# A change to a kernel

A Trainium2 kernel in raw Bass. Each change is traced through the code before it is run; then its result is given, and at the end why.

## The inputs

The reference program's inputs, by name, type and shape:

~~~text
x: float32 [2048, 256]
adj: int32 [2048, 2048]
L0_gnn_in_W: float32 [256, 256]
L0_gnn_in_b: float32 [256]
L0_gnn_out_W: float32 [256, 256]
L0_gnn_out_b: float32 [256]
L0_gnn_r_W: float32 [256, 768]
L0_gnn_r_b: float32 [256]
L0_gnn_z_W: float32 [256, 768]
L0_gnn_z_b: float32 [256]
L0_gnn_h_W: float32 [256, 768]
L0_gnn_h_b: float32 [256]
L0_gnn_o1_W: float32 [256, 256]
L0_gnn_o1_b: float32 [256]
L0_gnn_o2_W: float32 [256, 256]
L0_gnn_o2_b: float32 [256]
L1_gnn_w_self: float32 [256, 256]
L1_gnn_w_neigh: float32 [256, 256]
~~~

## The kernel

This version passes the check below. Parts that the changes do not touch are left out, as marked.

~~~python
from contextlib import ExitStack
import concourse.bass as bass
from concourse import mybir
ALU = mybir.AluOpType
ACT = mybir.ActivationFunctionType
AX = mybir.AxisListType
F32 = mybir.dt.float32
F16 = mybir.dt.float16
F8 = mybir.dt.float8e4
I32 = mybir.dt.int32
P = 128
N = 2048
D = 256
STEPS = 5
TILES = N // P
HALF = TILES // 2
CHUNK = 512
CHUNKS = N // CHUNK
PER_CHUNK = CHUNK // P
FT = D // P
# ... lines 21 to 26 left out
STATE_SCALE = 2.0 ** 10
HEAD_SCALE = 2.0 ** 11
# ... lines 29 to 52 left out
           for f in range(FT)]
GROUP0_BANKS = [0, 1, 0, 1, 0, 1, 0, 1, 2, 3, 0, 1, 0, 1, 2, 3]
# ... lines 55 to 61 stand in the diff
DEG_TOP_AT = (8, 8)
COLUMNS = [c * PER_CHUNK + k for c in ORDER for k in range(PER_CHUNK)]
ROWS = [0, 1, 2, 3, 8, 9, 10, 11, 4, 5, 6, 7, 12, 13, 14, 15]
STAGING = 4
HEADS_AT = CHUNKS * STEPS - 2
SCALE_AT = HEADS_AT - 1
RING = [6, 7, 5]
TURN_W_BANKS = [6, 0, 6]
COMBINED_BANKS = [2, 4, 2]
# ... lines 71 to 80 stand in the diff
    ctx = ExitStack()
    with ctx:
# ... lines 83 to 85 left out
        def sem(name):
            return ctx.enter_context(nc.semaphore(name))
# ... lines 88 to 91 left out
        W16 = sb("W16", [P, 2, 3, KT, D], F16)
        work = sb("work", [P, 22528], F16)
        ident = sb("ident", [P, P], F32)
        ident16 = sb("ident16", [P, P], F16)
        ones16 = sb("ones16", [P, P], F16)
        ones32 = sb("ones32", [P, P], F32)
        wmax = sb("wmax", [P, 4], F32)
        wtop = sb("wtop", [P, 5], F32)
        wbound = sb("wbound", [P, 4], F32)
# ... lines 101 to 108 left out
        mv = sb("mv", [P, TILES, 2], F32)
        half_v = sb("half_v", [P, TILES], F32)
        rstd = sb("rstd", [P, TILES], F32)
# ... lines 112 to 120 left out
        s_col = sb("s_col", [P, TILES], F32)
# ... lines 122 to 156 left out
        x1 = late32[:, 4096:8192].rearrange("p (t d) -> p t d", d=D)
        h2 = late32[:, 8192:12288].rearrange("p (t d) -> p t d", d=D)
# ... lines 159 to 170 left out
        shift = half_v
        psum = ctx.enter_context(nc.psum_tensor("psum", [P, 8, CHUNK], F32))
        bank = [psum[:, i, :] for i in range(8)]
# ... lines 174 to 180 left out
        biases_turned = sem("biases_turned")
        biases_ready = sem("biases_ready")
        adj_loaded = [sem(f"adj_loaded{b}") for b in range(STAGING)]
        dve_chain = sem("dve_chain")
        w_maxed = sem("w_maxed")
        w_max_turned = sem("w_max_turned")
        w_top_ready = sem("w_top_ready")
        w_top_spread = sem("w_top_spread")
        sigma_ready = sem("sigma_ready")
# ... lines 190 to 245 left out
        state_new = sem("state_new")
# ... lines 247 to 265 left out
        norm_ready = sem("norm_ready")
        h2t_hi = sem("h2t_hi")
        h2t_split = sem("h2t_split")
# ... lines 269 to 273 left out
        o2_taken = sem("o2_taken")
        h2_ready = sem("h2_ready")
# ... lines 276 to 281 stand in the diff
        out_ready = sem("out_ready")
        stored = sem("stored")
        def chunk_of(c):
            return slice(c * CHUNK, (c + 1) * CHUNK)
        def tile_cols(base, b, e):
            return slice(base + 256 * b + e, base + 256 * b + 256, 2)
# ... lines 288 to 315 left out
        def _(sp):
# ... lines 317 to 326 left out
            for i, it in enumerate(ROWS):
                if i == STAGING:
                    for k, src in enumerate((in_b, out_b)):
                        sp.dma_start(b_all[:, k * D:(k + 1) * D],
                                     src.rearrange("(a d) -> a d", a=1).broadcast_to([P, D])).then_inc(b_all_loaded, 16)
# ... lines 332 to 334 left out
            sp.wait_ge(done["P4"], 4 * (STEPS - 1) - 2)
            for w, src in enumerate((o1_W, w_self, o2_W, w_neigh)):
                sp.dma_start(head_n[w // 2][:, w % 2], src.rearrange("(g p) d -> p g d", p=P)).then_inc(head_loaded, 16)
            sp.dma_start(o2b_all, o2_b.rearrange("(a d) -> a d", a=1).broadcast_to([P, D])).then_inc(xr_loaded, 16)
# ... lines 339 to 341 left out
            for b in range(2 * CHUNKS):
                sp.wait_ge(out_ready, b + 1)
                first = ORDER[b // 2] * CHUNK + (b % 2) * 256
                sp.dma_start(out[first:first + 256, :].rearrange("(p e) d -> p e d", e=2),
                             x1[:, 2 * b:2 * b + 2, :]).then_inc(stored, 16)
            sp.wait_ge(stored, 16 * 2 * CHUNKS)
        @block.gpsimd
        def _(pool):
            nc.gpsimd.memset(ident[:, :], 0.0).then_inc(ident_zeroed, 1)
            nc.gpsimd.memset(ones16[:, :], 1.0)
            nc.gpsimd.memset(ones32[:, :], 1.0).then_inc(ones_ready, 1)
# ... lines 353 to 356 left out
            nc.gpsimd.tensor_copy(ident16[:, :], ident[:, :]).then_inc(ident16_ready, 1)
# ... lines 358 to 363 left out
            def diag_column(n):
                pool.wait_ge(cols_summed, COLUMNS.index(n) + 1)
# ... lines 366 to 371 left out
            def build(kinds):
                p, d = 1, 1
                for k in kinds:
                    for i in range(HALF):
                        piece = [x_piece(d, p, j)[:, i, :] for j in range(7)]
                        if k == T1:
                            pool.wait_ge(sum0_done, 16)
                            ins = nc.gpsimd.tensor_tensor(piece[T1], piece[X12], piece[X11], ALU.subtract, saturate=False)
                        elif k == T3:
                            ins = nc.gpsimd.tensor_tensor(piece[T3], piece[X22], piece[X12], ALU.subtract, saturate=False)
                        elif k == T2:
                            pool.wait_ge(pool_chain, i + 1)
                            ins = nc.gpsimd.tensor_tensor(piece[T2], piece[T3], piece[X11], ALU.add, saturate=False)
                        else:
                            pool.wait_ge(pool_chain, HALF + i + 1)
                            ins = nc.gpsimd.tensor_tensor(piece[T4], piece[X21], piece[T2], ALU.subtract, saturate=False)
# ... lines 388 to 391 left out
            def residuals():
                pool.wait_ge(xr_loaded, 16 * (CHUNKS + 1))
                for t in range(TILES):
                    nc.gpsimd.tensor_tensor(xr[:, t, :], xr[:, t, :], o2b_all, ALU.add).then_inc(xb_ready, 1)
            def add_c22(n):
                pool.wait_ge(u3_kept, n + 1)
                nc.gpsimd.tensor_tensor(scratch[:, 2, :], scratch[:, 2, :], scratch[:, 3, :],
                                        ALU.add).then_inc(c22_added, 1)
# ... lines 400 to 421 left out
        def _(act):
# ... lines 423 to 443 left out
            def combined(q):
                act.wait_ge(sigma_ready, 1)
# ... lines 446 to 450 left out
            def own_weights(q):
                act.wait_ge(own_w_turned, q + 1)
                act.wait_ge(sigma_ready, 1)
                nc.scalar.activation(W16[:, HI, q, 4:6, :].rearrange("p k n -> p (k n)"), bank[OWN_W_BANKS[q]],
                                     ACT.Copy, scale=sigma[:, q:q + 1]).then_inc(own_w_hi, 1)
            def first_norm(first, final):
                act.wait_ge(norms_ready, 1)
                for j in range(first, final):
                    ins = nc.scalar.activation(xs[:, j, :], xs[:, j, :], ACT.Relu, bias=shift0[:, j:j + 1],
                                               scale=rstd0[:, j:j + 1])
                ins.then_inc(h0_scaled, 1)
            def take_biases():
                act.wait_ge(biases_turned, 1)
                nc.scalar.activation(biases[:, :], bank[1][:, 0:4 * FT], ACT.Copy).then_inc(biases_ready, 1)
            def first_left(i):
# ... lines 466 to 470 left out
                nc.scalar.activation(Lp[:, HI, piece, :, :], xs[:, HALF * h:HALF * h + HALF, f * P:(f + 1) * P],
                                     ACT.Relu).then_inc(first_hi, 1)
# ... lines 473 to 476 left out
            def sum_column(n):
                act.wait_ge(cols_folded, COLUMNS.index(n) + 1)
# ... lines 479 to 485 left out
            def split_uv0(i):
# ... lines 487 to 496 left out
                nc.scalar.activation(uv[:, 4 * q + 2 * d + f, HI, :], src, ACT.Copy,
                                     scale=u_scale[:, 0:1]).then_inc(uv0_hi, 1)
# ... lines 499 to 511 left out
            def split_uv(t, p, d, c):
# ... lines 513 to 528 left out
                nc.scalar.activation(uv[:, 4 * q + 2 * d + f, HI, :], src, ACT.Copy,
                                     scale=u_scale[:, 0:1]).then_inc(uv_hi[c], 1)
            def split_state(K):
                t, pos = divmod(K, CHUNKS)
                for f in range(FT):
# ... lines 534 to 537 left out
                    else:
                        act.wait_ge(state_new, FT * (K - CHUNKS) + f + 1)
                    nc.scalar.activation(s_own[:, HI, f, :], state_t[:, f, chunk_of(ORDER[pos])], ACT.Copy,
                                         scale=k_scale[:, 0:1]).then_inc(s_hi, 1)
            def switch_on(K, n):
# ... lines 543 to 546 left out
                if q == Z and K >= 1:
                    act.wait_ge(state_new, FT * (K - 1) + m + 1)
                dst = zt[:, m, :] if q == Z else b
                nc.scalar.activation(dst, b, ACT.Tanh if q == H else ACT.Sigmoid,
                                     bias=gate_b[:, u:u + 1], scale=inv[:, q:q + 1]).then_inc(gate_on, 1)
            def split_rs(K, f):
# ... lines 553 to 555 left out
                nc.scalar.activation(s_reset[:, HI, f, :], gate_bank(K % CHUNKS, f), ACT.Copy,
                                     scale=k_scale[:, 0:1]).then_inc(rs_hi, 1)
# ... lines 558 to 567 left out
            def split_left(t, i):
                h, piece = LEFTS[i]
                if piece in COMBS:
                    act.wait_ge(comb_dve, 8 * t + 4 * h + COMBS.index(piece) + 1)
                else:
                    act.wait_ge(turned, NB * t + BASES.index((h, piece)) + 1)
# ... lines 574 to 578 left out
                nc.scalar.activation(Lp[:, HI, piece, 4 * h:4 * h + 4, :], left_source(i), ACT.Copy,
                                     scale=STATE_SCALE).then_inc(left_hi, 1)
            def split_final(c):
                act.wait_ge(state_new, FT * (CHUNKS * (STEPS - 1) + c + 1))
                nc.scalar.activation(fin[:, c, HI, :, :], state_t[:, :, chunk_of(ORDER[c])], ACT.Copy,
                                     scale=HEAD_SCALE).then_inc(final_hi, 1)
            def turned_heads():
                act.wait_ge(head_scaled, 1)
                for w in (O1, SELF):
                    act.wait_ge(head_turned, w + 1)
                    nc.scalar.activation(head_t[:, HI, w, :, :], bank[w].rearrange("p (k d) -> p k d", k=FT),
                                         ACT.Copy, scale=head_scale[:, w:w + 1]).then_inc(head_hi, 1)
# ... lines 591 to 597 left out
            def hidden_on(c):
                for g, b in enumerate(TH_BANKS[c]):
# ... lines 600 to 605 stand in the diff
                first_half = pos == 2 and t < STEPS - 1
                second_half = pos == 3 and t < STEPS - 1
                if first_half and t >= 1:
                    copy_base(t, 3)
                    split_left(t, 2)
# ... lines 611 to 618 stand in the diff
                        copy_base(t, 3)
                        split_left(t, 1)
                    else:
# ... lines 622 to 630 stand in the diff
                        split_left(t, 2)
# ... lines 632 to 634 left out
                elif second_half:
# ... lines 636 to 641 stand in the diff
                    copy_base(t, 5)
# ... lines 643 to 649 stand in the diff
                    if t == 0:
                        split_left(t, 5)
                    split_left(t, 6)
                elif K == HEADS_AT:
# ... lines 654 to 659 stand in the diff
                copy_base(t, 7)
# ... lines 661 to 731 left out
            for t in range(1, STEPS):
# ... lines 733 to 751 left out
                for d in range(2):
# ... lines 753 to 755 left out
                    if d == 1 and t < STEPS - 1:
# ... lines 757 to 763 left out
                chunk(CHUNKS * t + 2)
# ... lines 765 to 779 stand in the diff
                    nc.scalar.activation(h2t[:, HI, f, chunk_of(c)], bank[b], ACT.Copy,
                                         scale=HEAD_SCALE).then_inc(h2t_hi, 1)
            def park(c):
                for b in range(2 * c, 2 * c + 2):
                    act.wait_ge(self_summed, b + 1)
# ... lines 785 to 793 stand in the diff
            normalise(2)
            normalise(3)
# ... lines 796 to 801 left out
        def _(dve):
            chain = [0]
            def link(ins):
                chain[0] += 1
                ins.then_inc(dve_chain, 1)
                dve.wait_ge(dve_chain, chain[0])
            def inverse_root(sl):
                nc.vector.tensor_scalar(half_v[:, sl], mv[:, sl, 1], EPS, -0.5, ALU.add, ALU.mult)
                link(nc.vector.tensor_scalar(tmp[:, sl], mv[:, sl, 1], EPS, None, ALU.add))
                link(nc.vector.tensor_scalar(rstd[:, sl].bitcast(I32), tmp[:, sl].bitcast(I32), 1, None,
                                             ALU.logical_shift_right))
                link(nc.vector.tensor_scalar(rstd[:, sl].bitcast(I32), rstd[:, sl].bitcast(I32), -1.0,
                                             float(RSQRT_GUESS), ALU.mult, ALU.add))
                for _ in range(3):
                    link(nc.vector.tensor_tensor(tmp[:, sl], rstd[:, sl], rstd[:, sl], ALU.mult))
                    link(nc.vector.tensor_tensor(tmp[:, sl], tmp[:, sl], half_v[:, sl], ALU.mult))
                    link(nc.vector.scalar_tensor_tensor(rstd[:, sl], tmp[:, sl], 1.5, rstd[:, sl],
                                                        ALU.add, ALU.mult))
# ... lines 820 to 837 left out
            def low_combined(q):
                dve.wait_ge(wc_hi, q + 1)
                for h in range(2):
                    ins = nc.vector.scalar_tensor_tensor(W16[:, LO, q, 2 * h:2 * h + 2, :].rearrange("p k n -> p (k n)"),
# ... lines 842 to 851 left out
            def bias_term(q):
                c = c_gate[:, 2 * q:2 * q + 2, :].rearrange("p m s -> p (m s)")
                for m in range(FT):
                    ins = nc.vector.tensor_tensor(b_prod[:, m, :], wst[q][:, m, 0:2 * D], b_all, ALU.mult)
# ... lines 856 to 858 left out
            def first_low(i):
                f, h, piece = FIRST_LEFT[i]
                dve.wait_ge(first_hi, (1, 3, 2, 4)[i])
                nc.vector.scalar_tensor_tensor(Lp[:, LO, piece, :, :],
                                               xs[:, HALF * h:HALF * h + HALF, f * P:(f + 1) * P], 0.0,
                                               Lp[:, HI, piece, :, :], ALU.max, ALU.subtract).then_inc(first_split, 1)
# ... lines 865 to 872 left out
            def take_adj(i):
                it = ROWS[i]
                I, b, e = it // HALF, (it // 2) % 4, it % 2
                dve.wait_ge(adj_turned, i + 1)
                first = 256 * (b % 2) + e
                nc.vector.tensor_copy(
                    Xu16[:, b // 2, 2 * I:2 * I + 2, :, first:first + 255:2].rearrange("p h b n -> p (h b) n"),
                    bank[RING[i % 3]].bitcast(F16).rearrange("p (k n) -> p k n", n=P)).then_inc(adj_t_ready, 1)
            def normalise0(c):
                for j in range(4 * c, 4 * c + 4):
                    ins = nc.vector.tensor_scalar(xs[:, j, :], xs[:, j, :], mv[:, j, 0:1], rstd0[:, j:j + 1],
                                                  ALU.subtract, ALU.mult)
                ins.then_inc(h0_dve, 1)
            def fold_columns(n):
                nc.vector.tensor_tensor(folded[:, n, :].bitcast(F8).rearrange("p (q n) -> p q n", q=2),
                                        column_tile(n, 0), column_tile(n, 1), ALU.add,
                                        saturate=False).then_inc(cols_folded, 1)
            dve.wait_ge(in_w_loaded, 16 * 2)
            nc.vector.tensor_reduce(wmax[:, 3:4], inw.rearrange("p s k n -> p (s k n)"), AX.X, ALU.max,
# ... lines 892 to 895 left out
            stats_of(1)
# ... lines 897 to 903 stand in the diff
            inverse_root(slice(0, TILES))
            nc.vector.tensor_scalar(rstd0[:, :], rstd[:, :], STATE_SCALE, None, ALU.mult)
            nc.vector.scalar_tensor_tensor(shift0[:, :], mv[:, :, 0], -STATE_SCALE, rstd[:, :],
                                           ALU.mult, ALU.mult).then_inc(norms_ready, 1)
# ... lines 908 to 930 stand in the diff
            dve.wait_ge(wc_parked, 3)
            bias_term(0)
            take_adj(4)
            take_adj(5)
            take_adj(6)
            take_adj(7)
# ... lines 937 to 940 left out
            take_adj(8)
            first_state(2)
            bias_term(2)
            take_adj(9)
            first_state(3)
            take_adj(10)
            low_combined(0)
            first_state(4)
            take_adj(11)
# ... lines 950 to 958 left out
            dve.wait_ge(adj_cast, TILES)
            dve.wait_ge(adj_t_ready, TILES)
# ... lines 961 to 963 left out
            dve.wait_ge(cols_summed, TILES)
# ... lines 965 to 980 left out
            def build(count):
                for d, p, k, i in BUILD[built[0]:built[0] + count]:
                    piece = [x_piece(d, p, j)[:, 2 * i:2 * i + 2, :] for j in range(7)]
                    if k == T1:
                        if i == 0:
                            dve.wait_ge(sum0_done, 8 * d + 4 * p + (4 if d == 0 else 2))
                        ins = nc.vector.tensor_tensor(piece[T1], piece[X12], piece[X11], ALU.subtract, saturate=False)
# ... lines 988 to 990 left out
                    if k == T3:
                        if d == 0 and i == 0:
                            dve.wait_ge(uv0_split, 8 * p + 4)
                        ins = nc.vector.tensor_tensor(piece[T3], piece[X22], piece[X12], ALU.subtract, saturate=False)
                    elif k == T2:
                        dve.wait_ge(dve_chain, made[d, p, T3, i])
                        ins = nc.vector.tensor_tensor(piece[T2], piece[T3], piece[X11], ALU.add, saturate=False)
                    else:
                        dve.wait_ge(dve_chain, made[d, p, T2, i])
                        ins = nc.vector.tensor_tensor(piece[T4], piece[X21], piece[T2], ALU.subtract, saturate=False)
# ... lines 1001 to 1015 left out
            def add_c11(t, p, d):
# ... lines 1017 to 1019 left out
                nc.vector.tensor_tensor(scratch[:, 0, :], bank[SET_BANKS[d][2]], scratch[:, 0, :],
                                        ALU.add).then_inc(c11_added, 1)
            def add_c12(t, p, d):
# ... lines 1023 to 1025 left out
                nc.vector.tensor_tensor(scratch[:, 1, :], bank[SET_BANKS[d][1]], scratch[:, 1, :],
                                        ALU.add).then_inc(c12_added, 1)
# ... lines 1028 to 1042 left out
            def add_degrees(K, n):
# ... lines 1044 to 1049 left out
                nc.vector.scalar_tensor_tensor(b, deg[:, 1, cols], c_gate[:, u, 1:2], b,
                                               ALU.mult, ALU.add).then_inc(gate_biased, 1)
# ... lines 1052 to 1065 left out
            def update(K, f):
# ... lines 1067 to 1070 left out
                nc.vector.tensor_tensor(st, h, st, ALU.subtract).then_inc(state_new, 1)
# ... lines 1072 to 1077 left out
            def combine_left(t, h, piece):
                base = 8 * t + 4 * h
                block = {k: bank[BASE_BANKS[BASES.index((h, k))]] for k in (L11, L12, L22, L21)}
                if piece == S1:
                    dve.wait_ge(base_copied, 4 * t + (1 if h == 0 else 4))
                    dve.wait_ge(turned, NB * t + (3 if h == 0 else 8))
                    if h == 0:
# ... lines 1085 to 1087 left out
                        ins = nc.vector.tensor_tensor(scratch[:, 0, :], block[L22], scratch[:, 3, :], ALU.add)
                    else:
                        dve.wait_ge(left_split, NT * t + 7)
                        ins = nc.vector.tensor_tensor(scratch[:, 0, :], block[L21], scratch[:, 0, :], ALU.add)
                elif piece == S2:
                    dve.wait_ge(comb_dve, base + 1)
                    ins = nc.vector.tensor_tensor(scratch[:, 1, :], scratch[:, 0, :], block[L11], ALU.subtract)
                elif piece == S3:
                    dve.wait_ge(base_copied, 4 * t + (1 if h == 0 else 4))
                    dve.wait_ge(comb_dve, base + 1)
                    ins = nc.vector.tensor_tensor(scratch[:, 3, :], block[L11], scratch[:, 3, :], ALU.subtract)
                else:
                    dve.wait_ge(comb_dve, base + 2)
                    if h == 0:
                        ins = nc.vector.tensor_tensor(scratch[:, 2, :], block[L12], scratch[:, 1, :], ALU.subtract)
                    else:
                        dve.wait_ge(base_copied, 4 * t + 3)
                        ins = nc.vector.tensor_tensor(scratch[:, 2, :], scratch[:, 2, :], scratch[:, 1, :], ALU.subtract)
# ... lines 1106 to 1116 left out
            def split_final(c):
                dve.wait_ge(final_hi, c + 1)
                nc.vector.scalar_tensor_tensor(fin[:, c, LO, :, :], state_t[:, :, chunk_of(ORDER[c])], HEAD_SCALE,
                                               fin[:, c, HI, :, :], ALU.mult, ALU.subtract).then_inc(final_split, 1)
# ... lines 1121 to 1137 left out
            def first_layer_taken(b):
                dve.wait_ge(xb_ready, 2 * b + 2)
                dve.wait_ge(o2_summed, b + 1)
                rows = slice(2 * b, 2 * b + 2)
                nc.vector.tensor_tensor(x1[:, rows, :], bank[OUT_BANKS[b]].rearrange("p (t d) -> p t d", d=D),
                                        xr[:, rows, :], ALU.add).then_inc(o2_taken, 1)
            def first_layer_stats(c):
                dve.wait_ge(o2_taken, 2 * c + 2)
                for j in range(4):
                    ins = nc.vector.bn_stats(stats[:, j, :], x1[:, 4 * c + j, :])
                link(ins)
                for j in range(4):
                    ins = nc.vector.bn_aggr(mv[:, 4 * c + j, :], stats[:, j, :])
                link(ins)
            def first_layer(c):
# ... lines 1153 to 1158 stand in the diff
                first_half = pos == 2 and t < STEPS - 1
                second_half = pos == 3 and t < STEPS - 1
# ... lines 1161 to 1167 left out
                    split_left(t, 2)
                elif K == SCALE_AT:
# ... lines 1170 to 1176 stand in the diff
                        split_left(t, 0)
                    else:
# ... lines 1179 to 1184 left out
                    else:
                        combine_left(t, 0, S3)
# ... lines 1187 to 1192 stand in the diff
                        split_left(t, 2)
                        combine_left(t, 0, S2)
                    else:
                        combine_left(t, 0, S4)
# ... lines 1197 to 1202 stand in the diff
                        combine_left(t, 0, S3)
                    else:
# ... lines 1205 to 1211 left out
                        split_left(t, 5)
                elif second_half:
# ... lines 1214 to 1222 stand in the diff
                        split_state(K + 1, 1)
                        split_heads()
                    add_degrees(K, 4)
                    if K != HEADS_AT:
                        split_state(K + 1, 1)
                    if K == SCALE_AT:
# ... lines 1229 to 1236 stand in the diff
                    split_left(t, 6)
                update(K, 1)
# ... lines 1239 to 1243 left out
            link(nc.vector.tensor_scalar(sigma[:, :], sigma[:, :], k_scale[:, 0:1], None, ALU.mult))
# ... lines 1245 to 1267 left out
            for t in range(1, STEPS):
# ... lines 1269 to 1291 left out
                for d in range(2):
                    add_c11(t, 1, d)
                    split_uv(t, 1, d, C11)
                    if d == 1 and t < STEPS - 1:
# ... lines 1296 to 1300 left out
                    split_uv(t, 1, d, C21)
                chunk(CHUNKS * t + 2)
# ... lines 1303 to 1313 stand in the diff
                dve.wait_ge(norm_ready, i + 1)
                link(nc.vector.tensor_tensor(raw, x1[:, sl, 0], mv[:, sl, 0], ALU.subtract))
                link(nc.vector.scalar_tensor_tensor(raw, raw, HEAD_SCALE, rstd[:, sl], ALU.mult, ALU.mult))
                nc.vector.tensor_scalar(h2col[:, i, 0:2, :, 0], h2raw[:, :, :], 0.0, None, ALU.max)
                link(nc.vector.tensor_scalar(pos, raw, 0.0, None, ALU.max))
                nc.vector.tensor_tensor(h2col[:, i, 0:2, :, 1], h2pos[:, :, :], h2col[:, i, 0:2, :, 0], ALU.subtract)
                link(nc.vector.tensor_tensor(h2sum[:, :], h2pos[:, 0, :], h2pos[:, 1, :], ALU.add))
                link(nc.vector.tensor_copy(h2col[:, i, 2, :, 0], h2sum[:, :]))
                nc.vector.tensor_scalar(h2col[:, i, 3, :, :], h2col[:, i, 1, :, :], -1.0, None, ALU.mult)
                nc.vector.tensor_tensor(h2col[:, i, 2, :, 1], h2sum[:, :], h2col[:, i, 2, :, 0],
                                        ALU.subtract).then_inc(h2col_ready, 1)
            def split_h2(c):
                for f, b in enumerate(H2_BANKS[c]):
                    dve.wait_ge(h2t_hi, FT * c + f + 1)
# ... lines 1328 to 1349 stand in the diff
            def add_neighbours(b):
                dve.wait_ge(self_parked, b + 1)
                for n in (2 * b, 2 * b + 1):
                    ins = nc.vector.scalar_tensor_tensor(h2[:, n, :], wsum_all, s_col[:, n:n + 1], h2[:, n, :],
                                                         ALU.mult, ALU.add)
                ins.then_inc(both_added, 1)
            add_neighbours(0)
            for b in range(2 * CHUNKS):
# ... lines 1358 to 1360 left out
                rows = slice(2 * b, 2 * b + 2)
# ... lines 1362 to 1367 stand in the diff
            mm = nc.tensor.matmul
            def turn_w(q):
# ... lines 1370 to 1372 left out
                for m in range(FT):
                    for k in range(4):
                        last = nc.tensor.transpose(bank[TURN_W_BANKS[q] + m][:, k * P:(k + 1) * P],
                                                   wst[q][:, m, k * P:(k + 1) * P], ident[:, :])
                last.then_inc(w_turned, 1)
            def turn_own_w(q):
# ... lines 1379 to 1381 left out
                for k in range(FT):
                    for m in range(FT):
                        last = nc.tensor.transpose(bank[OWN_W_BANKS[q]][:, k * D + m * P:k * D + (m + 1) * P],
                                                   wst[q][:, m, (4 + k) * P:(5 + k) * P], ident[:, :])
# ... lines 1386 to 1418 left out
            def turn_adj(i):
# ... lines 1420 to 1424 left out
                elif i == 2:
# ... lines 1426 to 1431 left out
            def group0(g, i, half=None):
                p, d, q, f = GROUPS0[g]
                j, t, part = i // 16, i // 2 % 8, i % 2
                cols = slice(0, CHUNK) if half is None else slice(half * 256, half * 256 + 256)
                left = (L11 if j == 0 else L12) if f == 0 else (L21 if j == 0 else L22)
                last = mm(bank[GROUP0_BANKS[g]][:, cols], Lp[:, part, left, t, :], moving(d, p, 2 * q + j, t)[:, cols],
# ... lines 1438 to 1440 left out
            def first_groups():
# ... lines 1442 to 1448 stand in the diff
                            if i % 16 == 0:
# ... lines 1450 to 1454 left out
            def whole_group0(g):
                if g < EARLY:
                    pe.wait_ge(sum0_parked, g - 1)
                elif g < 10:
                    pe.wait_ge(state_first, 2 * CHUNKS)
                elif g < 12:
# ... lines 1461 to 1463 left out
                if g == 8:
                    pe.wait_ge(adj_cast, TILES)
                for i in range(32):
                    if (g, i) in TURN_ADJ_AT:
# ... lines 1468 to 1470 left out
                    if (g, i) == DEG_TOP_AT:
                        pe.wait_ge(deg_top_ready, 1)
                        mm(bank[7][:, 0:P], ones16[:, :], top_diag16, start=True, stop=True).then_inc(deg_top_spread, 1)
# ... lines 1474 to 1478 left out
            def spread_degrees(i):
# ... lines 1480 to 1482 left out
                else:
                    pe.wait_ge(adj_t_ready, TILES)
                if i % 2 == 0:
                    pe.wait_ge(diag_in, TILES)
# ... lines 1487 to 1490 left out
            def product(t, p, d, kind, tiles):
# ... lines 1492 to 1520 left out
                if tiles[-1] == HALF - 1:
                    pe.wait_ge(left_split, base + LEFTS.index((1, piece)) + 1)
# ... lines 1523 to 1552 left out
            def gate_rz(K, n):
# ... lines 1554 to 1563 left out
                else:
# ... lines 1565 to 1569 left out
                    else:
                        pe.wait_ge(state_new, FT * (K - 1) + m + 1)
# ... lines 1572 to 1601 left out
            def turn_left(t, i):
# ... lines 1603 to 1623 left out
                pe.wait_ge(state_new, FT * (CHUNKS * t + ORDER.index(c)) + f + 1)
# ... lines 1625 to 1628 left out
            def turn_heads():
                for c in (C11, C12, C21, C22):
                    pe.wait_ge(uv_split[c], 4 * (STEPS - 1))
                for w in range(4):
                    turn_head(w)
            def sum_head_max():
                pe.wait_ge(uv_split[C21], 4 * (STEPS - 1) - 2)
                pe.wait_ge(head_maxed, 1)
                pe.wait_ge(ones_ready, 1)
                mm(bank[3][:, 0:2], ones32[:, :], head_max[:, :], start=True, stop=True).then_inc(head_max_summed, 1)
            def turn_head(w):
                pe.wait_ge(head_loaded, 16 * 4)
                for k in range(FT):
                    for g in range(FT):
                        last = nc.tensor.transpose(bank[w][:, k * D + g * P:k * D + (g + 1) * P],
                                                   head_n[w // 2][:, w % 2, g, k * P:(k + 1) * P], ident[:, :])
                last.then_inc(head_turned, 1)
            def first_layer_hidden(c):
                pe.wait_ge(head_split, 2)
                if c == 0:
                    pe.wait_ge(o2_ready, 1)
                    pe.wait_ge(neigh_ready, 1)
                pe.wait_ge(final_split, c + 1)
# ... lines 1652 to 1658 stand in the diff
                            last = mm(bank[b], head_t[:, wp, O1, k, g * P:(g + 1) * P], fin[:, c, xp, k, :],
                                      start=(k == 0 and j == 0), stop=(k == FT - 1 and j == 2))
                    last.then_inc(th_summed, 1)
            def first_layer_out(c):
# ... lines 1663 to 1670 stand in the diff
                                      o2_t[:, k, :], start=(k == 0), stop=(k == FT - 1))
                    last.then_inc(o2_summed, 1)
            def chunk(K):
                t, pos = divmod(K, CHUNKS)
# ... lines 1675 to 1682 stand in the diff
                    if t < STEPS - 1 and (pos, n) == (3, 1):
                        turn_left(t, 4)
                        turn_left(t, 5)
                if K == HEADS_AT:
# ... lines 1687 to 1694 stand in the diff
            pe.wait_ge(ident16_ready, 1)
            pe.wait_ge(ones_ready, 1)
            for _ in range(WARM):
                mm(bank[7][:, 0:P], ones16[:, :], ones16[:, :], start=True, stop=True)
            turn_w(0)
            turn_w(1)
            combine(0)
# ... lines 1702 to 1714 stand in the diff
            turn_adj(1)
            turn_x(0)
# ... lines 1717 to 1723 stand in the diff
            pe.wait_ge(wc_split, 3)
# ... lines 1725 to 1731 left out
            for t in range(1, STEPS):
# ... lines 1733 to 1755 left out
                for d in range(2):
                    product(t, 1, d, "P1", ALL)
                    product(t, 1, d, "P2", ALL)
                    if d == 1 and t < STEPS - 1:
# ... lines 1760 to 1762 left out
                    if d == 1 and t < STEPS - 1:
# ... lines 1764 to 1768 left out
                chunk(CHUNKS * t + 3)
# ... lines 1770 to 1779 stand in the diff
                    last.then_inc(h2_turned, 1)
            def sum_neighbours(i):
                pe.wait_ge(h2col_ready, i + 1)
                for j in range(PER_CHUNK):
                    t = PER_CHUNK * i + j
                    for n in range(TILES):
                        c, k = ORDER[n // 4], n % 4
                        terms = ((X11, 1), (X21, 0)) if c < 2 else ((X22, 2), (T3, 3))
                        for h, (piece, kind) in enumerate(terms):
                            last = mm(bank[3][:, 2 * n:2 * n + 2],
                                      Xu8[:, c % 2, piece, t // 2, tile_cols(0, k // 2, k % 2), t % 2],
                                      h2col[:, i, kind, j, :], start=(t == 0 and n == 0 and h == 0),
                                      stop=(t == HALF - 1 and h == 1), skip_group_check=True)
                if i == 1:
# ... lines 1794 to 1805 stand in the diff
                        n = 2 * b + i
                        for k in range(FT):
                            for part, (wp, xp) in enumerate(((HI, HI), (HI, LO), (LO, HI))):
                                last = mm(bank[OWN_BANKS[b % 4]][:, i * D:(i + 1) * D],
                                          h2t[:, xp, k, n * P:(n + 1) * P], head_t[:, wp, SELF, k, :],
# ... lines 1811 to 1831 stand in the diff
_INS = ['x', 'adj', 'L0_gnn_in_W', 'L0_gnn_in_b', 'L0_gnn_out_W', 'L0_gnn_out_b', 'L0_gnn_r_W', 'L0_gnn_r_b',
        'L0_gnn_z_W', 'L0_gnn_z_b', 'L0_gnn_h_W', 'L0_gnn_h_b', 'L0_gnn_o1_W', 'L0_gnn_o1_b', 'L0_gnn_o2_W',
        'L0_gnn_o2_b', 'L1_gnn_w_self', 'L1_gnn_w_neigh']
def kernel(**inputs):
# ... lines 1836 to 1844 left out
    out = nc.dram_tensor("out_dram", (N, D), F32, kind="ExternalOutput").ap()
# ... lines 1846 to 1848 left out
~~~

## The check

Each version is built for the chip and then run in the instruction-level simulator with its race detector on. The run must end, and the outputs must be finite and agree with the reference within bounds. A version can fail by a data race, a semaphore race, a deadlock, NaN or inf, wrong values, a read of memory that it has not written, or a refusal by the build. The simulator fills memory that was never written with NaN and refuses most reads of bytes that still belong to an earlier tile. The race detector takes semaphore waits and drains, with what follows from them, as order. Queue order serves between TensorE's matmuls and transposes, except in the row-tile case below; on another engine it does not order a compute instruction's write after an earlier compute instruction's read, whatever the distance. It also counts as data races, when nothing orders them, two engines on one PSUM bank and 32-partition quadrant, reads included; two matmuls from different row tiles of one tiling mode into one bank and quadrant; and two Pool instructions in which different Q7 cores both read or both write the same 16 partitions, the cores being counted from each operand's start partition. A wait on an engine's compute instruction covers its earlier compute instructions. Most reads of SBUF or PSUM bytes last written under another tensor's name are refused, padding included.

## Change 1, to the kernel above

~~~diff
--- before.py
+++ after.py
@@ -55,7 +55,7 @@
 EARLY = 8
 WARM = 64
 SPLITS0 = [0, 1, 2, 3, 8, 9, 10, 11, 6, 7, 4, 5, 12, 13, 14, 15]
-TURN_ADJ_AT = {(0, 16): 2, (1, 20): 3, (0, 40): 4, (0, 56): 5, (1, 42): 6, (1, 56): 7, (2, 8): 8, (2, 18): 9,
+TURN_ADJ_AT = {(0, 16): 2, (1, 20): 3, (0, 36): 4, (0, 50): 5, (1, 34): 6, (1, 46): 7, (2, 8): 8, (2, 18): 9,
                (2, 30): 10, (3, 10): 11, (3, 24): 12, (4, 4): 13, (4, 14): 14, (4, 24): 15}
 TURN_X_AT = {(2, 12): 2, (2, 24): 3, (3, 2): 4, (3, 14): 5, (3, 28): 6, (4, 8): 7}
 SPREAD_AT = {(8, 24): (0, 1), (9, 8): (2, 3), (9, 24): (4, 5), (10, 8): (6, 7)}
@@ -71,10 +71,10 @@
 OWN_W_BANKS = [4, 2, 3]
 X_BANKS = [4, 5, 2, 3, 2, 3, 2, 3]
 WARM_ON = 48
-TH_BANKS = [(0, 1), (2, 3), (6, 7), (0, 1)]
+TH_BANKS = [(0, 1), (2, 3), (6, 7), (4, 5)]
 OUT_BANKS = [0, 1, 2, 3, 6, 7, 4, 5]
 OWN_BANKS = [6, 7, 4, 5]
-H2_BANKS = [(0, 1), (2, 4), (5, 0), (1, 2)]
+H2_BANKS = [(0, 1), (2, 0), (1, 2), (0, 3)]
 DEG_BANKS = [5, 6, 5, 6, 5, 6, 5, 6]
 def gnn_kernel(nc, x, adj, in_W, in_b, out_W, out_b, r_W, r_b, z_W, z_b, h_W, h_b,
                o1_W, o1_b, o2_W, o2_b, w_self, w_neigh, out):
@@ -276,6 +276,7 @@
         h2_turned = sem("h2_turned")
         h2col_ready = sem("h2col_ready")
         s_summed = sem("s_summed")
+        s_taken = sem("s_taken")
         self_summed = sem("self_summed")
         self_parked = sem("self_parked")
         both_added = sem("both_added")
@@ -600,6 +601,12 @@
                     act.wait_ge(th_summed, FT * c + g + 1)
                     nc.scalar.activation(th[:, g, chunk_of(c)], bank[b], ACT.Tanh, bias=o1b[:, g:g + 1],
                                          scale=head_inv[:, O1:O1 + 1]).then_inc(th_ready, 1)
+            def normalise(c):
+                act.wait_ge(norm_ready, c // 2 + 1)
+                for j in range(4 * c, 4 * c + 4):
+                    ins = nc.scalar.activation(h2[:, j, :], x1[:, j, :], ACT.Relu, bias=shift[:, j:j + 1],
+                                               scale=rstd[:, j:j + 1])
+                ins.then_inc(h2_ready, 1)
             def chunk(K):
                 t, pos = divmod(K, CHUNKS)
                 final = K == CHUNKS * STEPS - 1
@@ -611,8 +618,9 @@
                 switch_on(K, 0)
                 split_rs(K, 0)
                 if final:
-                    split_final(1)
                     hidden_on(0)
+                    hidden_on(1)
+                    split_final(2)
                 if first_half:
                     if t == 0:
                         split_left(t, 0)
@@ -622,9 +630,7 @@
                         split_left(t, 3)
                 switch_on(K, 1)
                 split_rs(K, 1)
-                if final:
-                    hidden_on(1)
-                elif K == HEADS_AT:
+                if K == HEADS_AT:
                     split_final(0)
                 if first_half:
                     if t == 0:
@@ -636,6 +642,8 @@
                     copy_base(t, 4)
                     split_left(t, 7)
                 switch_on(K, 2)
+                if K == HEADS_AT:
+                    split_final(1)
                 if first_half:
                     split_left(t, 4 if t == 0 else 5)
                 elif second_half:
@@ -643,7 +651,7 @@
                     split_left(t, 8)
                 switch_on(K, 3)
                 if final:
-                    split_final(2)
+                    normalise(0)
                 else:
                     split_state(K + 1)
                 if first_half:
@@ -654,6 +662,8 @@
                     turned_heads()
                     turned_neigh()
                 switch_on(K, 4)
+                if final:
+                    normalise(1)
                 switch_on(K, 5)
             def finish_left(t):
                 split_left(t, 9)
@@ -765,15 +775,6 @@
                 chunk(CHUNKS * t + 3)
                 if t < STEPS - 1:
                     finish_left(t)
-            hidden_on(2)
-            split_final(CHUNKS - 1)
-            hidden_on(3)
-            def normalise(c):
-                act.wait_ge(norm_ready, c // 2 + 1)
-                for j in range(4 * c, 4 * c + 4):
-                    ins = nc.scalar.activation(h2[:, j, :], x1[:, j, :], ACT.Relu, bias=shift[:, j:j + 1],
-                                               scale=rstd[:, j:j + 1])
-                ins.then_inc(h2_ready, 1)
             def turned_h2(c):
                 for f, b in enumerate(H2_BANKS[c]):
                     act.wait_ge(h2_turned, FT * c + f + 1)
@@ -785,9 +786,10 @@
                     nc.scalar.activation(h2[:, 2 * b:2 * b + 2, :],
                                          bank[OWN_BANKS[b % 4]].rearrange("p (t d) -> p t d", d=D),
                                          ACT.Copy, scale=head_inv[:, SELF:SELF + 1]).then_inc(self_parked, 1)
-            normalise(0)
-            normalise(1)
+            hidden_on(2)
+            split_final(CHUNKS - 1)
             turned_h2(0)
+            hidden_on(3)
             act.wait_ge(wsum_summed, 1)
             nc.scalar.activation(wsum_all, bank[3][:, 0:D], ACT.Copy).then_inc(wsum_ready, 1)
             turned_h2(1)
@@ -897,7 +899,8 @@
             stats_of(2)
             dve.wait_ge(ident16_ready, 1)
             dve.wait_ge(w_max_turned, 1)
-            link(nc.vector.tensor_reduce(wtop[0:4, 0:1], bank[0][0:4, 0:P], AX.X, ALU.max))
+            dve.wait_ge(biases_ready, 1)
+            link(nc.vector.tensor_reduce(wtop[0:4, 0:1], bank[1][0:4, P:2 * P], AX.X, ALU.max))
             nc.vector.tensor_scalar(wtop[0:4, 1:5], ident[0:4, 0:4], wtop[0:4, 0:1], None,
                                     ALU.mult).then_inc(w_top_ready, 1)
             stats_of(3)
@@ -908,23 +911,23 @@
             dve.wait_ge(norms_ready, 1)
             normalise0(0)
             normalise0(3)
+            take_adj(0)
+            take_adj(1)
+            first_low(0)
+            first_low(2)
             dve.wait_ge(w_top_spread, 1)
-            link(nc.vector.tensor_scalar(wbound[:, 3:4], bank[0][:, 3:4], float(D), 1.0, ALU.mult, ALU.max))
-            link(nc.vector.tensor_scalar(wbound[:, 0:3], bank[0][:, 0:3], wbound[:, 3:4], 2.0 ** -100,
+            link(nc.vector.tensor_scalar(wbound[:, 3:4], bank[1][:, 2 * P + 3:2 * P + 4], float(D), 1.0, ALU.mult, ALU.max))
+            link(nc.vector.tensor_scalar(wbound[:, 0:3], bank[1][:, 2 * P:2 * P + 3], wbound[:, 3:4], 2.0 ** -100,
                                          ALU.mult, ALU.max))
             link(nc.vector.tensor_scalar(sigma[:, :].bitcast(I32), wbound[:, 0:3].bitcast(I32), EXP_MASK, None,
                                          ALU.bitwise_and))
             nc.vector.tensor_scalar(sigma[:, :].bitcast(I32), sigma[:, :].bitcast(I32), -1.0, (14 + 254) * MANT,
                                     ALU.mult, ALU.add).then_inc(sigma_ready, 1)
-            take_adj(0)
-            take_adj(1)
-            first_low(0)
-            first_low(2)
             first_state(0)
             first_state(1)
-            take_adj(2)
             first_low(1)
             first_low(3)
+            take_adj(2)
             take_adj(3)
             dve.wait_ge(sigma_ready, 1)
             dve.wait_ge(b_all_loaded, 16 * 2)
@@ -1153,6 +1156,11 @@
                 first_layer_taken(2 * c)
                 first_layer_taken(2 * c + 1)
                 first_layer_stats(c)
+            def norms(pair):
+                sl = slice(8 * pair, 8 * pair + 8)
+                inverse_root(sl)
+                nc.vector.scalar_tensor_tensor(shift[:, sl], mv[:, sl, 0], -1.0, rstd[:, sl],
+                                               ALU.mult, ALU.mult).then_inc(norm_ready, 1)
             def chunk(K):
                 t, pos = divmod(K, CHUNKS)
                 final = K == CHUNKS * STEPS - 1
@@ -1170,7 +1178,7 @@
                     max_heads()
                 split_rs(K, 0)
                 if final:
-                    split_final(1)
+                    split_final(2)
                 add_degrees(K, 1)
                 if first_half:
                     if t == 0:
@@ -1187,6 +1195,9 @@
                 split_rs(K, 1)
                 if K == HEADS_AT:
                     split_final(0)
+                elif final:
+                    first_layer(0)
+                    first_layer(1)
                 add_degrees(K, 2)
                 if first_half:
                     if t == 0:
@@ -1197,6 +1208,10 @@
                 elif second_half:
                     split_left(t, 7)
                 keep_part(K, 0)
+                if K == HEADS_AT:
+                    split_final(1)
+                elif final:
+                    norms(0)
                 if first_half:
                     if t == 0:
                         split_left(t, 3)
@@ -1214,9 +1229,7 @@
                     split_left(t, 8)
                 keep_part(K, 1)
                 if final:
-                    split_final(2)
                     add_degrees(K, 4)
-                    first_layer_taken(0)
                 else:
                     split_state(K + 1, 0)
                     if K == HEADS_AT:
@@ -1229,8 +1242,6 @@
                         scale_heads()
                 update(K, 0)
                 add_degrees(K, 5)
-                if final:
-                    first_layer_taken(1)
                 if first_half:
                     if t == 0:
                         split_left(t, 5)
@@ -1303,11 +1314,6 @@
                 chunk(CHUNKS * t + 3)
                 if t < STEPS - 1:
                     finish_left(t)
-            def norms(pair):
-                sl = slice(8 * pair, 8 * pair + 8)
-                inverse_root(sl)
-                nc.vector.scalar_tensor_tensor(shift[:, sl], mv[:, sl, 0], -1.0, rstd[:, sl],
-                                               ALU.mult, ALU.mult).then_inc(norm_ready, 1)
             def split_column(i):
                 sl = slice(8 * i, 8 * i + 8)
                 raw, pos = (v[:, :, :].rearrange("p k j -> p (k j)") for v in (h2raw, h2pos))
@@ -1328,22 +1334,19 @@
                     nc.vector.scalar_tensor_tensor(h2t[:, LO, f, chunk_of(c)], bank[b], HEAD_SCALE,
                                                    h2t[:, HI, f, chunk_of(c)],
                                                    ALU.mult, ALU.subtract).then_inc(h2t_split, 1)
-            first_layer_stats(0)
+            split_column(0)
             split_final(CHUNKS - 1)
-            first_layer(1)
-            norms(0)
-            split_column(0)
             first_layer(2)
+            split_h2(0)
             first_layer(3)
-            split_h2(0)
             norms(1)
             split_column(1)
             split_h2(1)
-            split_h2(2)
             nc.vector.tensor_scalar(deg_col[:, :], deg_col[:, :], 0.0, 1.0 / HEAD_SCALE, ALU.is_gt, ALU.mult)
             dve.wait_ge(s_summed, 1)
-            link(nc.vector.tensor_reduce(s_col[:, :], bank[3][:, 0:2 * TILES].rearrange("p (t s) -> p t s", s=2),
-                                         AX.X, ALU.add))
+            nc.vector.tensor_reduce(s_col[:, :], bank[3][:, 0:2 * TILES].rearrange("p (t s) -> p t s", s=2),
+                                    AX.X, ALU.add).then_inc(s_taken, 1)
+            dve.wait_ge(s_taken, 1)
             link(nc.vector.tensor_tensor(s_col[:, :], s_col[:, :], deg_col[:, :], ALU.mult))
             dve.wait_ge(wsum_ready, 1)
             flat = "p t d -> p (t d)"
@@ -1362,6 +1365,8 @@
                 nc.vector.scalar_tensor_tensor(x1[:, rows, :].rearrange(flat), h2[:, rows, :].rearrange(flat), 0.0,
                                                x1[:, rows, :].rearrange(flat), ALU.max, ALU.add).then_inc(out_ready, 1)
                 if b == 0:
+                    split_h2(2)
+                elif b == 1:
                     split_h2(3)
         @block.tensor
         def _(pe):
@@ -1442,7 +1447,8 @@
                 for half in range(2):
                     for g in range(2):
                         pe.wait_ge(adj_t_ready, 2 if half == 0 else 4)
-                        pe.wait_ge(sigma_ready if g == 0 else biases_ready, 1)
+                        if g == 1:
+                            pe.wait_ge(sigma_ready, 1)
                         for i in range(32):
                             if (g, 32 * half + i) in TURN_ADJ_AT:
                                 turn_adj(TURN_ADJ_AT[g, 32 * half + i])
@@ -1652,7 +1658,7 @@
                 if c == 2:
                     pe.wait_ge(gate_on, G * (CHUNKS * STEPS - 1) + 4)
                 if c == 3:
-                    pe.wait_ge(o2_taken, 2)
+                    pe.wait_ge(state_new, FT * STEPS * CHUNKS)
                 for g, b in enumerate(TH_BANKS[c]):
                     for k in range(FT):
                         for j, (wp, xp) in enumerate(((HI, HI), (LO, HI), (HI, LO))):
@@ -1663,8 +1669,6 @@
                 pe.wait_ge(th_ready, FT * (c + 1))
                 for j in range(2):
                     b = 2 * c + j
-                    if c == 3:
-                        pe.wait_ge(state_new, FT * STEPS * CHUNKS)
                     for i in range(2):
                         for k in range(FT):
                             last = mm(bank[OUT_BANKS[b]][:, i * D:(i + 1) * D], th[:, k, tile_cols(c * CHUNK, j, i)],
@@ -1675,8 +1679,12 @@
                 final = K == CHUNKS * STEPS - 1
                 for n in range(4):
                     gate_rz(K, n)
-                    if final and n < 2:
-                        first_layer_hidden(n)
+                    if final and n == 0:
+                        first_layer_hidden(0)
+                        first_layer_hidden(1)
+                    elif final and n == 1:
+                        first_layer_out(0)
+                        first_layer_out(1)
                     if t == 0 and (pos, n) == (2, 0):
                         for i in range(4):
                             turn_left(t, i)
@@ -1687,8 +1695,6 @@
                     turn_heads()
                 elif K == SCALE_AT:
                     sum_head_max()
-                if final:
-                    first_layer_out(0)
                 for m in range(FT):
                     gate_h_uv(K, m)
                     gate_h_rs(K, m)
@@ -1702,13 +1708,13 @@
             turn_w(2)
             pe.wait_ge(w_maxed, 4)
             pe.wait_ge(rwt_ready, 2)
-            nc.tensor.transpose(bank[0][0:4, 0:P], wmax[:, :], ident[:, :]).then_inc(w_max_turned, 1)
+            nc.tensor.transpose(bank[1][0:4, P:2 * P], wmax[:, :], ident[:, :]).then_inc(w_max_turned, 1)
             pe.wait_ge(biases_loaded, 16 * 4)
             nc.tensor.transpose(bank[1][:, 0:4 * FT], bias_rows,
                                 ident[0:4 * FT, 0:4 * FT]).then_inc(biases_turned, 1)
             combine(1)
             pe.wait_ge(w_top_ready, 1)
-            mm(bank[0][:, 0:4], ones32[0:4, :], wtop[0:4, 1:5], start=True, stop=True).then_inc(w_top_spread, 1)
+            mm(bank[1][:, 2 * P:2 * P + 4], ones32[0:4, :], wtop[0:4, 1:5], start=True, stop=True).then_inc(w_top_spread, 1)
             combine(2)
             pe.wait_ge(rwt_ready, 3)
             turn_adj(0)
@@ -1717,7 +1723,7 @@
             turn_x(1)
             pe.wait_ge(biases_ready, 1)
             for _ in range(WARM_ON):
-                mm(bank[1][:, 0:P], ones16[:, :], ones16[:, :], start=True, stop=True)
+                mm(bank[0][:, 0:P], ones16[:, :], ones16[:, :], start=True, stop=True)
             first_groups()
             for g in range(2, 12):
                 whole_group0(g)
@@ -1770,10 +1776,12 @@
             def turn_h2(c):
                 pe.wait_ge(h2_ready, c + 1)
                 for f, b in enumerate(H2_BANKS[c]):
-                    if b in OUT_BANKS[2:] and (c, f) != (3, 1):
-                        pe.wait_ge(o2_taken, OUT_BANKS.index(b) + 1)
-                    elif c >= 2:
-                        pe.wait_ge(h2t_split, FT * (c - 2) + f)
+                    if FT * c + f < 3:
+                        pe.wait_ge(o2_taken, FT * c + f + 1)
+                    elif (c, f) == (3, 1):
+                        pe.wait_ge(s_taken, 1)
+                    else:
+                        pe.wait_ge(h2t_split, FT * c + f - 2)
                     for j in range(4):
                         last = nc.tensor.transpose(bank[b][:, j * P:(j + 1) * P],
                                                    h2[:, 4 * c + j, f * P:(f + 1) * P], ident[:, :])
@@ -1794,12 +1802,10 @@
                     last.then_inc(s_summed, 1)
             def own_term(c):
                 pe.wait_ge(h2t_split, FT * (c + 1))
-                if c == 1:
-                    pe.wait_ge(h2t_split, 5)
                 for j in range(2):
                     b = 2 * c + j
-                    if b < 2:
-                        pe.wait_ge(o2_taken, 4 + b + 1)
+                    if b < 4:
+                        pe.wait_ge(o2_taken, OUT_BANKS.index(OWN_BANKS[b]) + 1)
                     elif b >= 4:
                         pe.wait_ge(self_parked, b - 3)
                     for i in range(2):
@@ -1811,21 +1817,20 @@
                                           start=(k == 0 and part == 0), stop=(k == FT - 1 and part == 2))
                     last.then_inc(self_summed, 1)
             first_layer_hidden(2)
-            first_layer_out(1)
             first_layer_out(2)
+            turn_h2(0)
             first_layer_hidden(3)
-            first_layer_out(3)
-            turn_h2(0)
             pe.wait_ge(o2_taken, 4)
             for k in range(FT):
                 last = mm(bank[3][:, 0:D], ones32[:, :], neigh_t[:, k, :], start=(k == 0), stop=(k == FT - 1))
             last.then_inc(wsum_summed, 1)
+            first_layer_out(3)
             turn_h2(1)
             pe.wait_ge(wsum_ready, 1)
             sum_neighbours(0)
             own_term(0)
+            sum_neighbours(1)
             turn_h2(2)
-            sum_neighbours(1)
             turn_h2(3)
             for c in range(1, CHUNKS):
                 own_term(c)
~~~

### Trace

1. The hunks, in order.
   - `TURN_ADJ_AT`: adjacency turns 4 to 7 move earlier inside groups 0 and 1.
   - `TH_BANKS`, `H2_BANKS`: chunk 3's hidden layer goes to banks 4,5. The h2 turns use (0,1),(2,0),(1,2),(0,3).
   - A new semaphore `s_taken`.
   - ACT: `normalise` is defined earlier. `split_final(1)` moves to HEADS_AT (K=18). `hidden_on(1)` and `split_final(2)` move within K=19, and `normalise(0/1)` move into it. The tail is reordered.
   - DVE start: `wtop` and `wbound` read bank 1 instead of bank 0. A wait on `biases_ready` is added, and the sigma block moves after `first_low(2)`.
   - DVE end: `first_layer(0)`, `first_layer(1)` and `norms(0)` move into K=19. `split_h2(2/3)` move into the output loop, and `s_col`'s reduce increments `s_taken`.
   - PE: group 0 loses its sigma wait and group 1 its biases wait. Hidden, out, turn and neighbour orders and their waits change. The w_max transpose and its spread go to bank 1, and WARM_ON to bank 0.

2. Adjacency turns. Issue order is 2 at (0,16), 3 at (1,20), then in half 1 (0,36), (0,50), (1,34), (1,46): still 2 to 7 in order. RING has three banks, so turn i needs `take_adj(i-3)`. Half 1 begins with `adj_t_ready >= 4`, so takes 0 to 3 are done and turns 4, 5 and 6 are free. Turn 7 needs take 4, which needs only turn 4. No cycle appears in the printed lines.

3. Bank 1 at the start. `turn_w(1)` used banks 0,1; PE waits `rwt_ready >= 2` before the w_max transpose writes `bank[1][0:4, P:2*P]`, then the biases transpose writes columns 0 to 7. Could DVE read w_max while PE or ACT is on bank 1? DVE waits `biases_ready`, which follows ACT's read, which follows `biases_turned`. So both transposes and ACT's read come before the DVE read. The second transpose clears bits, not data, as the Trainium skill's PSUM page states, so w_max survives it.
   The spread matmul into columns 256 to 259 waits `w_top_ready`, hence follows ACT's and DVE's reads. DVE's `wbound` reads follow `w_top_spread`. The next writer of bank 1 is group 1, which waits `sigma_ready`, incremented after both linked reads. Closed.

4. Bank 0 at the start. WARM_ON writes it after `rwt_ready` 2 and 3, so `turn_w(1)`'s result has been taken. Nobody reads the warm values, and group 0 follows on the same PE queue. Group 0's dropped sigma wait protected only the old bank 0 read. Group 1's dropped biases wait is already held by PE before WARM_ON.

5. Does the new `biases_ready` wait close a cycle? DVE now needs ACT's `take_biases` before `w_top_ready`, hence before `norms_ready` and sigma. PE supplies `biases_turned` before it waits on `w_top_ready`. ACT's call order is left out. A cycle would close if `take_biases` stood behind, say, `first_norm`, `combined`, `own_weights` or a result of `combine(2)`; no printed line shows that.
   Likewise sigma now follows `first_low(0)` and `first_low(2)`, which need first_hi 1 and 2; a call that waits on sigma, such as `combined` or `own_weights`, would have to stand ahead of `first_left` on ACT. This is left open by the printed lines. `take_adj(0/1)` before sigma needs `turn_adj(0/1)`, issued after the spread matmul's wait on `w_top_ready`, `combine(2)` and `rwt_ready` 3: no wait on sigma among these.

6. K=18. ACT's `split_final(1)` waits state_new 2*(16+2) = 36, reached at the end of K=17. DVE's half waits final_hi 2 after `keep_part(K,0)`, while ACT supplies it right after `switch_on(K,2)`. The increments stay in the order c = 0, 1, 2, 3.

7. K=19. PE: gate 0, hidden(0), hidden(1), gate 1, out(0), out(1). Hidden(1) needs final_split 2, met at K=18. Banks 2,3 held `turn_head(2)` and `turn_head(3)`; hidden(0) waits `o2_ready` and `neigh_ready` first, as well as `head_split`.
   ACT runs `hidden_on(0)`, `hidden_on(1)`, then `split_final(2)` (state_new 38, end of K=18). Out(0) needs th_ready 2, out(1) th_ready 4: both given before ACT's `switch_on(K,1)`. DVE's `first_layer(0/1)` stand after `split_rs(K,1)` and need o2_summed 1 to 4, which PE issues before gate 2. The xb_ready 8 comes from `residuals`, which waits on loads alone in the printed lines.
   `norms(0)` follows `keep_part(K,0)`, and ACT's `normalise(0)` follows `switch_on(K,3)`. No cycle.

8. Is the statistics chain ordered? `first_layer_stats` links the last bn_stats and the last bn_aggr, covering the earlier ones. `inverse_root` links each dependent step. `shift` is `half_v`; it is overwritten after the last link, and ACT reads it after `norm_ready`. `norms(1)` touches columns 8 to 15 only. The earlier writes to h2 rows 0 to 7 rest on the layout of `late32`, which is left out.

9. The tail on PE: hidden(2), out(2), turn_h2(0), hidden(3), wsum, out(3), turn_h2(1). Hidden(3) into banks 4,5 waits state_new 40, after the last gate update. Its final_split 4 needs ACT `split_final(3)`, which follows `hidden_on(2)`, and DVE after `split_column(0)`: available. Out(3) rewrites banks 4,5 after th_ready 8. ACT's `hidden_on(3)` stands behind `turned_h2(0)`, whose turn precedes hidden(3) on PE, so this does not block.

10. Bank reuse in `turn_h2`:
   - (0,0), (0,1), (1,0): banks 0, 1, 2 with o2_taken 1, 2, 3, the out tiles of those banks.
   - (1,1): bank 0 waits h2t_split 1, the split of (0,0).
   - (2,0): bank 1, split 2. (2,1): bank 2, split 3. (3,0): bank 0, split 4.
   - (3,1): bank 3 waits `s_taken`, after DVE reads the neighbour sums.
   The wsum use of bank 3 is closed by o2_taken 4 and `wsum_ready`. A split increment implies that ACT's high read is done, since DVE waits `h2t_hi`.

11. Own terms. b = 0..3 use banks 6, 7, 4, 5 with o2_taken 5, 6, 7, 8. That matches OUT_BANKS positions 4 to 7. Later b wait `self_parked` b-3. The dropped h2t_split 5 wait guarded the former H2 use of bank 5, which is gone.

12. Could DVE's delayed `split_h2` stall the end? `turn_h2(2)` needs splits 2 and 3; `turn_h2(3)` needs split 4 and `s_taken`. `s_taken` needs `sum_neighbours(1)`, now ahead of `turn_h2(2)`, and that needs only `split_column(1)`. Own_term(0) lets ACT park b = 0,1, so DVE's loop can start.
   Own_term(1) needs split 4 only. Own_term(2) needs split 6, given after b=0; own_term(3) needs 8, given after b=1. If the left-out loop lines look one tile ahead, b=1 needs self_parked 3, from own_term(1), which is free. `normalise(2/3)` precede the ACT lines left out. No cycle in the printed lines.

13. `s_col`: the reduce increments `s_taken` and DVE waits for it before reading `s_col`, so the replaced link is made good. `dve_chain` and its Python counter both skip that step.

14. Weighing. Each changed bank has a matching wait and the printed orders have no cycle. The riskiest new access is DVE's w_max read in bank 1, closed by `dve.wait_ge(biases_ready, 1)`. What remains is ACT's early call order and the `late32` layout, both left out. The forecast is a pass, with deadlock at the start as the leading alternative.

Verdict before the run: it passes the check (chance of passing: 66 in 100).

### Result

The version passed the check. It also gave the right result on a Trainium2 chip.

## Why change 1 passed

A near version failed with a data race:

~~~text
PsumBankConflict: PSUM bank conflict (core 0): DVE READ(psum) and the earlier Activation READ(psum) both use PSUM bank 1, partitions 0-31, and nothing orders them: the earlier instruction is Activation instruction #6 and engine DVE is only synchronized with Activation instructions through #2.
Prior Instruction I-328 : ACT Activation wait:S[biases_turned]>=1 out=[dt.float32@biases_set:[[8, 128], [1, 8]]] in=[dt.float32@psum_set+512:[[4096, 128], [1, 8]], 0, 1, 0] func=ActivationFunctionType.Copy  update:S[biases_ready]++1
[cut]
~~~

From that version to this one:

~~~diff
--- before.py
+++ after.py
@@ -900,4 +900,5 @@
             dve.wait_ge(ident16_ready, 1)
             dve.wait_ge(w_max_turned, 1)
+            dve.wait_ge(biases_ready, 1)
             link(nc.vector.tensor_reduce(wtop[0:4, 0:1], bank[1][0:4, P:2 * P], AX.X, ALU.max))
             nc.vector.tensor_scalar(wtop[0:4, 1:5], ident[0:4, 0:4], wtop[0:4, 0:1], None,
~~~

The easiest break is at the start, where the change gathers three uses in bank 1: the w_max transpose into `bank[1][0:4, P:2 * P]`, the biases transpose into columns 0 to 7, and the spread into columns 256 to 259.

ACT's `take_biases` reads 128 partitions of `bank[1][:, 0:4 * FT]`. DVE's reduce reads partitions 0 to 3 of the same bank, so both touch quadrant 0. The columns are disjoint, but the check and the Trainium skill's PSUM page both judge by bank and quadrant, reads included.

`dve.wait_ge(biases_ready, 1)` keeps them apart: ACT raises that semaphore on its read, and that read waits for `biases_turned`. The same wait puts the biases transpose before the DVE read. The near version lacks exactly this line; of bank 1's uses it waits only for `w_max_turned`, raised by the earlier transpose. Its message names a DVE read and ACT's I-328, whose output is `biases_set` and whose update is `biases_ready`, and says that DVE was synchronized only through Activation #2 while the read is #6. The DVE side is very likely the `wtop` reduce; the message does not print it.

The later uses also close: the spread waits for `w_top_ready`, and group 1 waits for `sigma_ready`, which follows both `wbound` reads.

The trace in hindsight. Step 3 decided it, and step 14 named the very line whose absence broke the near version.

Step 2 is false in "needs only turn 4": `take_adj(4)` also stands on DVE's queue behind `dve.wait_ge(b_all_loaded, 16 * 2)`, `dve.wait_ge(wc_parked, 3)` and `bias_term(0)`. Its finding of no cycle stands.

Step 1 is false in saying that both `split_h2(2/3)` move into the output loop: `split_h2(3)` already stood there after `b == 0` and only moves to `b == 1`.

Step 12 has the gap of step 2: on PE's queue `sum_neighbours(1)` also stands behind `turn_h2(1)`, the `wsum_ready` wait and `own_term(0)`, and `own_term(1)` waits for `o2_taken` 7 and 8 besides split 4. Its finding also stands.

Step 5 rested on ACT's left-out call order, step 8 on the left-out `late32` layout, and step 12 on a supposed look-ahead in the output loop. The pass shows that no deadlock or detected race arose from them in that run; the layout and loop lines themselves remain unprinted.

To carry over. When small results are moved into a PSUM bank that another engine still reads, check that the new reader waits for that engine's read of the same bank and quadrant, even at disjoint columns, and not only for the matmul or transpose that wrote its own columns.
